# A change to a kernel

A Trainium2 kernel in Tile. Each change is traced through the code before it is run; then its result is given, and at the end why.

## The reference

~~~python
import numpy as np
import jax
import jax.numpy as jnp
def _softmax(x, axis=-1):
    return jax.nn.softmax(x, axis=axis)
def _gelu(x):
    return jax.nn.gelu(x, approximate=True)
def _silu(x):
    return jax.nn.silu(x)
def _sigmoid(x):
    return jax.nn.sigmoid(x)
def _layernorm(x, axis=-1, eps=1e-05):
    m = jnp.mean(x, axis=axis, keepdims=True)
    v = jnp.var(x, axis=axis, keepdims=True)
    return (x - m) / jnp.sqrt(v + eps)
def _scatter_add(tgt, idx, src, axis=0):
    return tgt.at[idx].add(src)
def _segment_sum(src, seg, n):
    return jax.ops.segment_sum(src, seg, n)
kernel_name = 'mk_gnn_resnorm_d2_gnn_r16_6e7d3a'
def setup_inputs(seed: int=0):
    np.random.seed(seed)
    _w = jnp.asarray
    def _rec_inputs():
        import jax
        import jax.numpy as jnp
        _gk = jax.random.key(seed)
        x = -0.0006008 + 1.001 * jax.random.normal(jax.random.fold_in(_gk, 1), (6250, 256), jnp.float32)
        src = jax.random.randint(jax.random.fold_in(_gk, 2), (100000,), 0, 6250, jnp.int32)
        dst = jnp.minimum((6250 * jax.random.uniform(jax.random.fold_in(_gk, 3), (100000,)) ** 2.0).astype(jnp.int32), 99999)
        _o = jnp.argsort(dst, stable=True)
        src = src[_o]
        dst = dst[_o]
        edge_attr_64 = -9.77346e-05 + 0.999888 * jax.random.normal(jax.random.fold_in(_gk, 12), (100000, 64), jnp.float32)
        return (x, src, dst, edge_attr_64)
    x, src, dst, edge_attr_64 = _rec_inputs()
    def _L0_gnn_setup():
        import jax, jax.numpy as jnp
        import numpy as np
        N_NODES = 625
        N_EDGES = 20000
        D = 256
        key = jax.random.key(seed)
        k1, k2, k3, k4, k5 = jax.random.split(key, 5)
        x = jax.random.normal(k1, (N_NODES, D), dtype=jnp.float32)
        src = jax.random.randint(k2, (N_EDGES,), 0, N_NODES, dtype=jnp.int32)
        dst = jax.random.randint(k3, (N_EDGES,), 0, N_NODES, dtype=jnp.int32)
        s = 1.0 / np.sqrt(D)
        theta_w = jax.random.uniform(k4, (D, D), jnp.float32, -s, s)
        theta_b = jnp.zeros((D,), jnp.float32)
        phi_w = jax.random.uniform(k5, (D, D), jnp.float32, -s, s)
        phi_b = jnp.zeros((D,), jnp.float32)
        return {'x': x, 'src': src, 'dst': dst, 'theta_w': theta_w, 'theta_b': theta_b, 'phi_w': phi_w, 'phi_b': phi_b}
    _L0_gnn_all = _L0_gnn_setup()
    _L0_gnn_in = {k: v for k, v in _L0_gnn_all.items() if k in ('theta_w', 'theta_b', 'phi_w', 'phi_b')}
    del _L0_gnn_all
    def _L1_gnn_setup():
        import jax, jax.numpy as jnp
        import numpy as np
        N_NODES = 3125
        N_EDGES = 50000
        FEAT = 256
        EDIM = 64
        OUT = 256
        key = jax.random.key(seed)
        ks = jax.random.split(key, 12)
        s_in = 1.0 / np.sqrt(FEAT)
        s_u = 1.0 / np.sqrt(OUT + EDIM)
        s_ro = 1.0 / np.sqrt(OUT)
        return {'x': jax.random.normal(ks[0], (N_NODES, FEAT), jnp.float32), 'he': jax.random.normal(ks[1], (N_EDGES, EDIM), jnp.float32), 'src': jax.random.randint(ks[2], (N_EDGES,), 0, N_NODES, jnp.int32), 'dst': jax.random.randint(ks[3], (N_EDGES,), 0, N_NODES, jnp.int32), 'W_in': jax.random.normal(ks[4], (FEAT, OUT), jnp.float32) * s_in, 'b_in': jnp.zeros((OUT,), jnp.float32), 'W_u0': jax.random.normal(ks[5], (OUT + EDIM, OUT), jnp.float32) * s_u, 'b_u0': jnp.zeros((OUT,), jnp.float32), 'W_u1': jax.random.normal(ks[6], (OUT + EDIM, OUT), jnp.float32) * s_u, 'b_u1': jnp.zeros((OUT,), jnp.float32), 'W_ro': jax.random.normal(ks[7], (OUT, OUT), jnp.float32) * s_ro, 'b_ro': jnp.zeros((OUT,), jnp.float32)}
    _L1_gnn_all = _L1_gnn_setup()
    _L1_gnn_in = {k: v for k, v in _L1_gnn_all.items() if k in ('W_in', 'b_in', 'W_u0', 'b_u0', 'W_u1', 'b_u1', 'W_ro', 'b_ro')}
    del _L1_gnn_all
    return {'x': x, 'src': src, 'dst': dst, 'edge_attr_64': edge_attr_64, 'L0_gnn_theta_w': _L0_gnn_in['theta_w'], 'L0_gnn_theta_b': _L0_gnn_in['theta_b'], 'L0_gnn_phi_w': _L0_gnn_in['phi_w'], 'L0_gnn_phi_b': _L0_gnn_in['phi_b'], 'L1_gnn_W_in': _L1_gnn_in['W_in'], 'L1_gnn_b_in': _L1_gnn_in['b_in'], 'L1_gnn_W_u0': _L1_gnn_in['W_u0'], 'L1_gnn_b_u0': _L1_gnn_in['b_u0'], 'L1_gnn_W_u1': _L1_gnn_in['W_u1'], 'L1_gnn_b_u1': _L1_gnn_in['b_u1'], 'L1_gnn_W_ro': _L1_gnn_in['W_ro'], 'L1_gnn_b_ro': _L1_gnn_in['b_ro']}
def reference(x, src, dst, edge_attr_64, L0_gnn_theta_w, L0_gnn_theta_b, L0_gnn_phi_w, L0_gnn_phi_b, L1_gnn_W_in, L1_gnn_b_in, L1_gnn_W_u0, L1_gnn_b_u0, L1_gnn_W_u1, L1_gnn_b_u1, L1_gnn_W_ro, L1_gnn_b_ro):
    import jax
    import jax.numpy as jnp
    def _L0_gnn_ref(x, src, dst, theta_w, theta_b, phi_w, phi_b):
        import jax, jax.numpy as jnp
        import numpy as np
        N_NODES = 625
        N_EDGES = 20000
        D = 256
        x_src = x[src]
        x_dst = x[dst]
        theta_x = (x_dst - x_src) @ theta_w.T + theta_b
        phi_x = x_src @ phi_w.T + phi_b
        e = jax.nn.relu(theta_x + phi_x)
        out = jax.ops.segment_max(e, dst, num_segments=x.shape[0])
        return jnp.where(jnp.isfinite(out), out, 0.0)
    def _L1_gnn_ref(x, he, src, dst, W_in, b_in, W_u0, b_u0, W_u1, b_u1, W_ro, b_ro):
        import jax, jax.numpy as jnp
        import numpy as np
        N_NODES = 3125
        N_EDGES = 50000
        FEAT = 256
        EDIM = 64
        OUT = 256
        n = x.shape[0]
        hv = x @ W_in + b_in
        deg = jax.ops.segment_sum(jnp.ones_like(dst, jnp.float32), dst, num_segments=n)
        has_in = (deg > 0)[:, None]
        for W, b in ((W_u0, b_u0), (W_u1, b_u1)):
            m = jnp.concatenate([hv[src], he], axis=-1)
            m = jax.nn.relu(m @ W + b)
            msg = jax.ops.segment_max(m, dst, num_segments=n)
            hv = jnp.where(has_in, msg + hv, hv)
        return jax.nn.relu(hv @ W_ro + b_ro)
    x = _layernorm(x + _L0_gnn_ref(x, src, dst, L0_gnn_theta_w, L0_gnn_theta_b, L0_gnn_phi_w, L0_gnn_phi_b), axis=-1)
    x = _layernorm(x + _L1_gnn_ref(x, edge_attr_64, src, dst, L1_gnn_W_in, L1_gnn_b_in, L1_gnn_W_u0, L1_gnn_b_u0, L1_gnn_W_u1, L1_gnn_b_u1, L1_gnn_W_ro, L1_gnn_b_ro), axis=-1)
    return x
_drawn_inputs = setup_inputs
def setup_inputs(seed=0):
    import zlib
    import numpy as np
    out = dict(_drawn_inputs(seed))
    spreads = {'L0_gnn_theta_b': (0.0, 0.1),
     'L0_gnn_phi_b': (0.0, 0.1),
     'L1_gnn_b_in': (0.0, 0.1),
     'L1_gnn_b_u0': (0.0, 0.1),
     'L1_gnn_b_u1': (0.0, 0.338),
     'L1_gnn_b_ro': (0.0, 0.315)}
    factors = {}
    for name, (base, spread) in spreads.items():
        noise = np.random.default_rng([zlib.crc32(name.encode()), seed]).standard_normal(out[name].shape)
        drawn = base * np.exp(spread * noise) if base else spread * noise
        out[name] = jnp.asarray(drawn.astype(out[name].dtype))
    for name, factor in factors.items():
        out[name] = (out[name] * factor).astype(out[name].dtype)
    return out
~~~

## The kernel

This version passes the check below. Parts that the changes do not touch are left out, as marked.

~~~python
from contextlib import ExitStack
import concourse.bass as bass
import concourse.tile as tile
from concourse import mybir
from concourse._compat import with_exitstack
from concourse.ap import dram_disjoint_views
F32 = mybir.dt.float32
BF16 = mybir.dt.bfloat16
I32 = mybir.dt.int32
AF = mybir.ActivationFunctionType
OP = mybir.AluOpType
AX = mybir.AxisListType
PSUM = bass.MemoryType.PSUM
DRAM = bass.MemoryType.DRAM
P = 128
N = 6250
D = 256
DE = 64
E = 100000
NT = 49
K = 8
GE = P * K
NG = -(-E // GE)
EP = NG * GE
STEPS = EP // P
W = DE + 2
# ... lines 27 to 40 stand in the diff
        return max(b for b in range(NB) if P * FIRST[b] <= max(p, 0))
    return near(P * t, -SLACK), near(P * (t + 1), SLACK)
SPAN = [span(t) for t in range(NT)]
@with_exitstack
def any_order(
    ctx: ExitStack, tc: tile.TileContext, x, xT, src, dst, he, th_wT, th_b, ph_wT, ph_b,
    w_in, b_in, w_u0, b_u0, w_u1, b_u1, w_ro, b_ro, out,
):
    nc = tc.nc
    const = ctx.enter_context(tc.tile_pool(name="any_const", bufs=1))
    dram = ctx.enter_context(tc.tile_pool(name="any_dram", bufs=1, space=DRAM))
    psum = ctx.enter_context(tc.tile_pool(name="any_psum", bufs=2, space=PSUM))
    jmp = const.tile([P, P], I32)
    nc.gpsimd.iota(jmp, pattern=[[1, P]], base=0, channel_multiplier=-1)
    ident = const.tile([P, P], F32)
    nc.vector.tensor_scalar(ident, jmp, 0.0, None, OP.is_equal)
    below = const.tile([P, P], F32)
    nc.vector.tensor_scalar(below, jmp, 0.0, None, OP.is_lt)
    above = const.tile([P, P], F32)
    nc.vector.tensor_scalar(above, jmp, 0.0, None, OP.is_gt)
    part_i = const.tile([P, 1], I32)
    nc.gpsimd.iota(part_i, pattern=[[0, 1]], base=0, channel_multiplier=1)
    part = const.tile([P, 1], F32)
    nc.vector.tensor_copy(part, part_i)
    col_i = const.tile([P, P], I32)
    nc.gpsimd.iota(col_i, pattern=[[1, P]], base=0, channel_multiplier=0)
    col = const.tile([P, P], BF16)
    nc.vector.tensor_copy(col, col_i)
    ones = const.tile([P, NT], F32)
    nc.vector.memset(ones, 1.0)
    eps = const.tile([P, 1], F32)
    nc.vector.memset(eps, EPS)
    low = const.tile([P, D], F32)
    nc.vector.memset(low, -BIG)
    rows = nc.dram_tensor("any_rows", [EP, W], F32, kind="Internal").ap()
    ways = dram_disjoint_views(rows, K)
    S = dram.tile([EP, D], F32, name="S_any")
    table = [dram.tile([N, D], F32, name=f"any_table{r}") for r in range(3)]
# ... lines 79 to 81 left out
    has = const.tile([P, NT], F32)
    end_i = const.tile([P, NT], I32)
    car_i = const.tile([P, NT], I32)
    lim = const.tile([P, STEPS], F32)
    lim2 = const.tile([P, P], F32)
    order = const.tile([P, STEPS, 2], I32)
    def height(t):
        return min(P, N - t * P)
    def broadcast(v, name):
        t = const.tile([P, D], F32, name=name)
        nc.scalar.dma_start(t, v.partition_broadcast(P))
        return t
    def weight(w, name):
        t = const.tile([P, 2, D], F32, name=name)
        nc.scalar.dma_start(t, w.rearrange("(k p) f -> p k f", p=P))
        return t
    tb = broadcast(th_b, "tb")
    pb = broadcast(ph_b, "pb")
    nc.vector.tensor_add(tb, tb, pb)
    bin_sb = broadcast(b_in, "bin_sb")
    bu = [broadcast(b_u0, "bu0"), broadcast(b_u1, "bu1")]
    bro = broadcast(b_ro, "bro")
    win_sb = weight(w_in, "win_sb")
    wu = [weight(w_u0[:D, :], "wu0"), weight(w_u1[:D, :], "wu1")]
    wro_sb = weight(w_ro, "wro_sb")
    thph = const.tile([P, 2, 2, D], F32)
# ... lines 108 to 111 left out
    for r, w in enumerate((w_u0, w_u1)):
        t = const.tile([P, 2, D], F32, name=f"whe{r}")
        nc.vector.memset(t, 0.0)
        for s in range(2):
            nc.scalar.dma_start(t[s * DE:(s + 1) * DE, s, :], w[D:, :])
        whe.append(t)
    with tc.tile_pool(name="any_sort1", bufs=1) as one, tc.tile_pool(name="any_sort", bufs=2) as pool:
        full = NG - 1
        rest = (E - full * GE) // K
        d_i = one.tile([P, NG, K], I32)
        s_i = one.tile([P, NG, K], I32)
        nc.vector.memset(d_i[:, full, :], PAD)
        nc.vector.memset(s_i[:, full, :], 0)
        for t, a in ((d_i, dst), (s_i, src)):
            nc.sync.dma_start(t[:, :full, :], a[:full * GE].rearrange("(g p j) -> p g j", p=P, j=K))
            nc.sync.dma_start(t[:rest, full, :], a[full * GE:].rearrange("(p j) -> p j", j=K))
        d_f = one.tile([P, NG * K], F32)
        nc.vector.tensor_copy(d_f, d_i.rearrange("p g j -> p (g j)"))
        bits = one.tile([P, NG * K], I32)
        lo = one.tile([P, NG * K], BF16)
        hi = one.tile([P, NG * K], BF16)
        nc.vector.tensor_scalar(bits, d_i.rearrange("p g j -> p (g j)"), P - 1, None, OP.bitwise_and)
        nc.vector.tensor_copy(lo, bits)
        nc.vector.tensor_scalar(bits, d_i.rearrange("p g j -> p (g j)"), 7, None, OP.arith_shift_right)
        nc.vector.tensor_copy(hi, bits)
        def one_hot(g):
            cut = slice(g * K, (g + 1) * K)
            ol = pool.tile([P, K, P], BF16, name="ol")
            nc.vector.tensor_tensor(ol, col.unsqueeze(1).to_broadcast([P, K, P]),
                                    lo[:, cut].unsqueeze(2).to_broadcast([P, K, P]), OP.is_equal)
            oh = pool.tile([P, K, NT], BF16, name="oh")
            nc.vector.tensor_tensor(oh, col[:, :NT].unsqueeze(1).to_broadcast([P, K, NT]),
                                    hi[:, cut].unsqueeze(2).to_broadcast([P, K, NT]), OP.is_equal)
            return ol, oh
        hist = psum.tile([P, 512], F32, tag="a", name="hist")
        for g in range(NG):
            ol, oh = one_hot(g)
            for j in range(K):
                nc.tensor.matmul(hist[:, :NT], ol[:, j, :], oh[:, j, :], start=(g == 0 and j == 0),
                                 stop=(g == NG - 1 and j == K - 1))
# ... lines 152 to 156 left out
        before = psum.tile([P, 512], F32, tag="a", name="before")
# ... lines 158 to 167 left out
        quot_i = one.tile([P, NT], I32)
        nc.vector.tensor_scalar(quot_i, end, 1.0 / STEPS, None, OP.mult)
# ... lines 170 to 173 left out
        nc.vector.scalar_tensor_tensor(over, owner, float(STEPS), end, OP.mult, OP.subtract)
        nc.vector.tensor_scalar(fix, over, 0.0, None, OP.is_gt)
        nc.vector.tensor_sub(owner, owner, fix)
        nc.vector.scalar_tensor_tensor(over, owner, float(STEPS), end, OP.mult, OP.subtract)
        nc.vector.tensor_scalar(fix, over, -float(STEPS), None, OP.is_le)
        nc.vector.tensor_add(owner, owner, fix)
        cross = one.tile([P, NT], F32)
        nc.vector.scalar_tensor_tensor(cross, owner, float(STEPS), start, OP.mult, OP.is_gt)
# ... lines 182 to 186 left out
        for g in range(NG):
            n = P if g < full else rest
            row = pool.tile([P, GE], I32, name="row")
            if g == full:
                nc.vector.memset(row, PAD)
            nc.sync.dma_start(row[:, :n * K], dst[g * GE:g * GE + n * K].partition_broadcast(P))
            line = pool.tile([P, K, W], F32, name="line", bufs=4)
            if g == full:
                nc.vector.memset(line[:, :, :DE], 0.0)
            nc.sync.dma_start(line[:n, :, :DE], he[g * GE:g * GE + n * K, :].rearrange("(p j) f -> p j f", j=K))
            line_i = line.bitcast(I32)
            nc.scalar.copy(line_i[:, :, DE], s_i[:, g, :])
            nc.scalar.copy(line_i[:, :, DE + 1], d_i[:, g, :])
            ol, oh = one_hot(g)
            row_lo = pool.tile([P, GE], I32, name="row_lo")
            nc.vector.tensor_scalar(row_lo, row, P - 1, None, OP.bitwise_and)
            olT = pool.tile([P, K, P], F32, name="olT")
            nc.vector.tensor_scalar(olT, row_lo.rearrange("p (q j) -> p j q", j=K), part, None, OP.is_equal)
            delta = psum.tile([P, 512], F32, tag="b", name="delta")
# ... lines 206 to 226 left out
            pos = pool.tile([P, K], I32, name="pos", bufs=4)
# ... lines 228 to 234 left out
        keep = one.tile([P, STEPS], F32)
# ... lines 236 to 242 left out
        nc.sync.dma_start(last[1:, :], rows_i.rearrange("(p s) w -> p s w", p=P)[:P - 1, STEPS - 1, DE + 1:])
        link = one.tile([P, 1], F32)
        nc.vector.tensor_tensor(link, last, order[:, 0, 1:2], OP.is_equal)
        nc.vector.tensor_mul(link, link, whole)
        nc.vector.tensor_scalar(link, link, 2.0 * BIG, -BIG, OP.mult, OP.add)
        link_p = psum.tile([P, 512], F32, tag="a", name="link_p")
        nc.tensor.transpose(link_p[:, :P], link.to_broadcast([P, P]), ident)
        nc.vector.tensor_copy(lim2, link_p[:, :P])
    node = ctx.enter_context(tc.tile_pool(name="any_node", bufs=1))
    x_sb = node.tile([P, NT, D], F32)
    h_sb = node.tile([P, NT, D], F32)
    early = ctx.enter_context(tc.tile_pool(name="any_early", bufs=1))
    for t in range(NT):
# ... lines 256 to 258 left out
        nc.scalar.dma_start(xt[:, :, :n], xT.rearrange("(k p) n -> p k n", p=P)[:, :, t * P:t * P + n])
        ps = psum.tile([P, 512], F32, tag="c", name="ps0", bufs=4)
        for k in range(2):
            nc.tensor.matmul(ps[:n, :], xt[:, k, :n], thph[:, k].rearrange("p a f -> p (a f)"),
                             start=(k == 0), stop=(k == 1))
        g0 = early.tile([P, D], F32, name="g", bufs=2)
        nc.scalar.copy(g0[:n], ps[:n, :D])
        nc.vector.tensor_add(h_sb[:n, t, :], ps[:n, D:], tb[:n])
        nc.scalar.dma_start(table[0][t * P:t * P + n, :], g0[:n])
    work = ctx.enter_context(tc.tile_pool(name="any_work", bufs=2))
    def edges(r):
        S_v = S.rearrange("(p s) f -> p s f", p=P)
        R_v = rows.rearrange("(p s) w -> p s w", p=P)
        prev = None
        for c in range(STEPS // K):
            run = work.tile([P, K, D], F32, name="run", bufs=2)
            for j in range(K):
                s = c * K + j
                nc.gpsimd.indirect_dma_start(
                    out=run[:, j, :], out_offset=None, in_=table[r],
                    in_offset=bass.IndirectOffsetOnAxis(ap=order[:, s, 0:1], axis=0))
            if r > 0:
                hr = work.tile([P, K, DE], F32, name="hr", bufs=3)
                nc.scalar.dma_start(hr, R_v[:, c * K:(c + 1) * K, :DE])
                hp = psum.tile([P, 512], F32, tag="a", name="hp")
                for q in range(K // 2):
                    nc.tensor.transpose(hp[:, q * P:(q + 1) * P], hr[:, 2 * q:2 * q + 2, :].rearrange("p s f -> p (s f)"), ident)
                hT = work.tile([P, K // 2, P], F32, name="hT")
                nc.scalar.copy(hT.rearrange("p q e -> p (q e)"), hp)
                for q in range(K // 2):
                    ps = psum.tile([P, 512], F32, tag="c", name="psh", bufs=4)
                    nc.tensor.matmul(ps, hT[:, q, :], whe[r - 1].rearrange("p s f -> p (s f)"),
                                     start=True, stop=True)
                    two = run[:, 2 * q:2 * q + 2, :].rearrange("p s f -> p (s f)")
                    nc.vector.tensor_add(two, two, ps)
            for j in range(K):
                s = c * K + j
                if s:
                    nc.vector.scalar_tensor_tensor(run[:, j, :], prev, lim[:, s:s + 1], run[:, j, :],
# ... lines 298 to 300 left out
        lp = psum.tile([P, 512], F32, tag="b", name="lp")
        for k in range(2):
            nc.tensor.transpose(lp[:, k * P:(k + 1) * P], prev[:, k * P:(k + 1) * P], ident)
        cT = work.tile([P, 2, P], F32, name="cT")
        for k in range(2):
            nc.vector.tensor_tensor_scan(cT[:, k, :], lim2, lp[:, k * P:(k + 1) * P], -BIG, OP.min, OP.max)
        cp = psum.tile([P, 512], F32, tag="b", name="cp")
        for k in range(2):
            nc.tensor.transpose(cp[:, k * P:(k + 1) * P], cT[:, k, :], ident)
        cs = work.tile([P, D], F32, name="cs")
        nc.vector.tensor_copy(cs, cp[:, :D])
        nc.sync.dma_start(carry[r][:P, :], cs)
    def best(r, t, n):
        m = work.tile([P, D], F32, name="m", bufs=3)
        nc.gpsimd.indirect_dma_start(out=m[:n], out_offset=None, in_=S,
                                     in_offset=bass.IndirectOffsetOnAxis(ap=end_i[:n, t:t + 1], axis=0))
        v = work.tile([P, D], F32, name="v", bufs=3)
# ... lines 318 to 321 left out
    def norm(dest, a, n):
        st = work.tile([P, nc.vector.BN_STATS_DIM], F32, name="st")
        nc.vector.bn_stats(st[:n], a)
        mv = work.tile([P, nc.vector.BN_AGGR_DIM], F32, name="mv")
        nc.vector.bn_aggr(mv[:n], st[:n])
        sd = work.tile([P, 1], F32, name="sd")
        nc.scalar.activation(sd[:n], mv[:n, 1:2], AF.Sqrt, bias=eps[:n])
        rs = work.tile([P, 1], F32, name="rs")
        nc.vector.reciprocal(rs[:n], sd[:n])
        nc.vector.tensor_scalar(dest, a, mv[:n, 0:1], rs[:n], OP.subtract, OP.mult)
    def project(a, n, w):
        tp = psum.tile([P, 512], F32, tag="b", name="tp")
        for k in range(2):
            nc.tensor.transpose(tp[:, k * P:k * P + n], a[:, k * P:(k + 1) * P], ident[:n, :n])
        aT = work.tile([P, 2, P], F32, name="aT", bufs=3)
        nc.scalar.copy(aT[:, :, :n], tp[:, :2 * P].rearrange("p (k e) -> p k e", k=2)[:, :, :n])
        ps = psum.tile([P, 512], F32, tag="c", name="psp", bufs=4)
        for k in range(2):
            nc.tensor.matmul(ps[:n, :D], aT[:, k, :n], w[:, k, :], start=(k == 0), stop=(k == 1))
        return ps[:n, :D]
    def to_table(r, t, n):
        ps = project(h_sb[:n, t, :], n, wu[r - 1])
        g1 = work.tile([P, D], F32, name="g", bufs=3)
        nc.vector.tensor_add(g1[:n], ps, bu[r - 1][:n])
        nc.scalar.dma_start(table[r][t * P:t * P + n, :], g1[:n])
    edges(0)
    for t in range(NT):
        n = height(t)
        m = best(0, t, n)
        nc.vector.tensor_add(m[:n], m[:n], h_sb[:n, t, :])
        nc.vector.tensor_scalar(m[:n], m[:n], 0.0, has[:n, t:t + 1], OP.max, OP.mult)
        nc.vector.tensor_add(m[:n], m[:n], x_sb[:n, t, :])
        norm(x_sb[:n, t, :], m[:n], n)
        ps = project(x_sb[:n, t, :], n, win_sb)
        nc.vector.tensor_add(h_sb[:n, t, :], ps, bin_sb[:n])
        to_table(1, t, n)
    for r in (1, 2):
        edges(r)
        for t in range(NT):
# ... lines 361 to 363 left out
            nc.vector.tensor_add(h_sb[:n, t, :], h_sb[:n, t, :], m[:n])
            if r == 1:
                to_table(2, t, n)
            else:
                ps = project(h_sb[:n, t, :], n, wro_sb)
                o = work.tile([P, D], F32, name="g", bufs=3)
                nc.vector.tensor_add(o[:n], ps, bro[:n])
                nc.vector.scalar_tensor_tensor(o[:n], o[:n], 0.0, x_sb[:n, t, :], OP.max, OP.add)
                y = work.tile([P, D], F32, name="y")
                norm(y[:n], o[:n], n)
                nc.sync.dma_start(out[t * P:t * P + n, :], y[:n])
@with_exitstack
def gnn_kernel(
    ctx: ExitStack, tc: tile.TileContext, x, xT, src, dst, he, th_wT, th_b, ph_wT, ph_b,
    w_in, b_in, w_u0, b_u0, w_u1, b_u1, w_ro, b_ro, pos, heT, xTn, xn, w_inT, out,
):
    nc = tc.nc
    const = ctx.enter_context(tc.tile_pool(name="const", bufs=1))
    dram = ctx.enter_context(tc.tile_pool(name="dram", bufs=1, space=DRAM))
    table = [dram.tile([ROWS, D], F32, name=f"table{r}") for r in range(3)]
    jmp = const.tile([P, P], I32)
    nc.gpsimd.iota(jmp, pattern=[[1, P]], base=0, channel_multiplier=-1)
    ident = const.tile([P, P], F32)
    nc.vector.tensor_scalar(ident, jmp, 0.0, None, OP.is_equal)
    above = const.tile([P, P], F32)
    nc.vector.tensor_scalar(above, jmp, 0.0, None, OP.is_gt)
    every = const.tile([P, P], F32)
    nc.vector.memset(every, 1.0)
    col_i = const.tile([P, P], I32)
    nc.gpsimd.iota(col_i, pattern=[[1, P]], base=0, channel_multiplier=0)
    col = const.tile([P, P], BF16)
    nc.vector.tensor_copy(col, col_i)
    col_f = const.tile([P, P], F32)
    nc.vector.tensor_copy(col_f, col_i)
    floor = const.tile([1, NB], F32)
    nc.vector.memset(floor, 0.0)
    ceil = const.tile([1, NB], F32)
    nc.vector.memset(ceil, float(PAD))
    for b in range(1, NB):
        done = [t for t in range(NT) if SPAN[t][1] < b]
        ahead = [t for t in range(NT) if SPAN[t][0] >= b]
        if done:
            nc.vector.memset(floor[:, b:b + 1], float(P * (done[-1] + 1)))
        if ahead:
# ... lines 408 to 439 stand in the diff
            out_of = pro.tile([1, 2, NB], F32, name="out_of", bufs=1)
            nc.vector.tensor_tensor(out_of[:, 0, :], fd[0:1, :], floor, OP.is_lt)
            nc.vector.tensor_tensor(out_of[:, 1, :], fd[0:1, :], ceil, OP.is_gt)
            bad = pro.tile([1, 1], F32, name="bad", bufs=1)
            nc.vector.tensor_reduce(bad, out_of.rearrange("p a b -> p (a b)"), AX.X, OP.max)
            nc.vector.tensor_max(downs[0:1, :], downs[0:1, :], bad)
# ... lines 446 to 452 stand in the diff
                "p (b s) -> p b s", s=BLOCKS[0]), AX.X, OP.min)
# ... lines 454 to 460 stand in the diff
            nc.vector.tensor_copy(hi, bits)
        turn = 0
        for g, xg in enumerate(parts):
            g0 = pro.tile([P, PART, D], F32, name="g0", bufs=3)
            for i in range(0, PART, 2):
                w = min(2, PART - i)
                ps = pps.tile([P, 512], F32, name="ps0")
                for q in range(w):
                    for k in range(2):
                        nc.tensor.matmul(ps[:, q * D:(q + 1) * D], xg[:, k, (i + q) * P:(i + q + 1) * P], wd[:, k, :],
                                         start=(k == 0), stop=(k == 1))
                put = g0[:, i:i + w, :].rearrange("p a f -> p (a f)")
                (nc.scalar.copy if turn % 2 else nc.vector.tensor_copy)(put, ps[:, :w * D])
                turn += 1
            nc.sync.dma_start(table[0][g * PART * P:(g + 1) * PART * P, :].rearrange("(a p) f -> p a f", p=P), g0)
# ... lines 476 to 478 left out
    with tc.If(bad > 0) as cmp:
        any_order(tc, x, xT, src, dst, he, th_wT, th_b, ph_wT, ph_b, w_in, b_in, w_u0, b_u0, w_u1, b_u1,
# ... lines 481 to 483 left out
@with_exitstack
def in_order(ctx: ExitStack, tc: tile.TileContext, g):
    nc = tc.nc
    table, ident, above, every, col, col_f = (g[n] for n in ("table", "ident", "above", "every", "col", "col_f"))
    whole, lim, lo, hi, s_s, fd, pd, ld, nd = (g[n] for n in ("whole", "lim", "lo", "hi", "s_s", "fd", "pd", "ld", "nd"))
    heT, xTn, xn, out = (g[n] for n in ("heT", "xTn", "xn", "out"))
    ctx.enter_context(tc.manual_schedule())
# ... lines 491 to 497 stand in the diff
    end_i = one.tile([P, NT], I32, name="end_i")
    eps = one.tile([P, 1], F32, name="eps")
    nc.vector.memset(eps, EPS)
    ones = one.tile([P, NT], F32, name="ones")
    nc.vector.memset(ones, 1.0)
    def weight(w, name):
        t = one.tile([P, 2, D], F32, name=name)
        nc.scalar.dma_start(t, w.rearrange("(k p) f -> p k f", p=P))
        return t
    def line(v, name):
        t = one.tile([1, D], F32, name=name)
        nc.scalar.dma_start(t, v.rearrange("(o f) -> o f", o=1))
        return t
    th = weight(g["th_wT"], "th")
    tb, pb = line(g["th_b"], "tb"), line(g["ph_b"], "pb")
    wcat = one.tile([P, 2, 2 * D], F32, name="wcat")
# ... lines 514 to 524 stand in the diff
    bro = line(g["b_ro"], "bro")
    whe = []
    for r, w in enumerate((g["w_u0"], g["w_u1"])):
        t = one.tile([P, 2, D], F32, name=f"whe{r}")
        nc.vector.memset(t, 0.0)
        for s in range(2):
            nc.scalar.dma_start(t[s * DE:(s + 1) * DE, s, :], w[D:, :])
        whe.append(t)
    link = one.tile([P, NB], F32, name="link")
# ... lines 534 to 537 left out
    nid = one.tile([P, NB], F32, name="nid")
    def lanes():
        goes = one.tile([P, NB], F32, name="goes")
        nc.vector.tensor_tensor(goes, ld, nd, OP.is_equal)
        nc.vector.tensor_mul(goes, goes, whole)
        nc.vector.tensor_scalar(goes, goes, -1.0, 1.0, OP.mult, OP.add)
        cross = one.tile([P, NB], F32, name="cross")
        nc.vector.tensor_tensor(cross, fd, pd, OP.is_equal)
        nc.vector.tensor_mul(goes, goes, cross)
        nc.vector.scalar_tensor_tensor(nid, fd, 1.0, goes, OP.add, OP.mult)
        nc.vector.tensor_scalar(nid, nid, -1.0, None, OP.add)
    def fuse(i):
        ps = psum.tile([P, 512], F32, tag="pr", name="fuse_p")
        for k in range(2):
# ... lines 552 to 574 stand in the diff
        nc.vector.tensor_copy(cnt, hist[:, :NT])
        ps = psum.tile([P, 512], F32, tag="pr", name="sums")
        nc.tensor.matmul(ps[:, :NT], above, cnt, start=True, stop=True)
        nc.tensor.matmul(ps[:, 64:64 + NT], every, cnt, start=True, stop=True)
        sums.append(ps)
        nc.vector.tensor_scalar(has, cnt, 0.0, None, OP.is_gt)
    def ends_b():
        lower, total = sums[0][:, :NT], sums[0][:, 64:64 + NT]
# ... lines 583 to 588 left out
    def stats(a, name):
        st = work.tile([P, nc.vector.BN_STATS_DIM], F32, name="st")
        nc.vector.bn_stats(st, a)
        mv = work.tile([P, nc.vector.BN_AGGR_DIM], F32, name="mv", bufs=4)
        nc.vector.bn_aggr(mv, st)
        sd = work.tile([P, 1], F32, name="sd", bufs=4)
        nc.scalar.activation(sd, mv[:, 1:2], AF.Sqrt, bias=eps)
        return mv, sd
    def norm(dest, a, mv, sd):
        nc.vector.reciprocal(sd, sd)
        nc.vector.tensor_scalar(dest, a, mv[:, 0:1], sd, OP.subtract, OP.mult)
    def turned(a):
        tp = psum.tile([P, 512], F32, tag="tp", name="tp")
        for k in range(2):
            nc.tensor.transpose(tp[:, k * P:(k + 1) * P], a[:, k * P:(k + 1) * P], ident)
        aT = work.tile([P, 2, P], F32, name="aT")
        nc.scalar.copy(aT.rearrange("p k e -> p (k e)"), tp[:, :2 * P])
        return aT
# ... lines 607 to 614 stand in the diff
        def at(slot, f, *a):
            tasks.setdefault(slot, []).append((f, a))
        S_w, S_r = S[r]
        carried_in = []
        pending = []
        def sources(s):
            if s % K == 0:
                runs[s // K] = work.tile([P, K, D], F32, name="run", bufs=4)
            nc.gpsimd.indirect_dma_start(
                out=runs[s // K][:, s % K, :], out_offset=None, in_=table[r],
                in_offset=bass.IndirectOffsetOnAxis(ap=s_s[:, s:s + 1], axis=0))
        def features(c):
            hT[c] = work.tile([P, K // 2, P], F32, name="hT", bufs=4)
            nc.scalar.dma_start(hT[c].rearrange("p q e -> p (q e)"), heT[c])
        def pair(i):
            c, q = divmod(i, K // 2)
            hp[i] = psum.tile([P, 512], F32, tag="he", name="hp")
# ... lines 632 to 634 left out
        def over_lanes(b, last):
            lp = psum.tile([P, 512], F32, tag="tp", name="lp")
            nc.tensor.transpose(lp[:, 2 * P:3 * P], link[:, b:b + 1].to_broadcast([P, P]), ident)
            lim2 = work.tile([P, P], F32, name="lim2")
            nc.scalar.copy(lim2, lp[:, 2 * P:3 * P])
            for k in range(2):
                nc.tensor.transpose(lp[:, k * P:(k + 1) * P], last[:, k * P:(k + 1) * P], ident)
            to, of = cT[b % 2], cT[(b + 1) % 2]
            def scan():
                for k in range(2):
                    nc.vector.tensor_tensor_scan(to[:, k, 1:], lim2, lp[:, k * P:(k + 1) * P],
                                                 of[:, k, P:] if b else 0.0, OP.min, OP.max)
                if b:
                    nc.scalar.copy(to[:, :, 0:1], of[:, :, P:])
                else:
                    nc.vector.memset(to[:, :, 0:1], 0.0)
            def back():
                cp = psum.tile([P, 512], F32, tag="tp", name="cp")
                for k in range(2):
                    nc.tensor.transpose(cp[:, k * P:(k + 1) * P], to[:, k, :P], ident)
                carried_in.append(b)
                nc.scalar.copy(cs[:, b % KEPT, :D], cp[:, :D])
            at(FIRST[b] + BLOCKS[b], scan)
            at(FIRST[b] + BLOCKS[b] + 1, back)
        def node(t, g, b):
# ... lines 660 to 662 left out
            def rows():
                o["m"] = work.tile([P, D], F32, name="m", bufs=7)
                i = nc.gpsimd.indirect_dma_start(
                    out=o["m"], out_offset=None, in_=S_r[:P * (FIRST[SPAN[t][1]] + BLOCKS[SPAN[t][1]]), :],
                    in_offset=bass.IndirectOffsetOnAxis(ap=end_i[:, t:t + 1], axis=0))
                for w in pending:
                    tc.add_manual_dep(i.ins, w.ins.name, mybir.DependencyInfo(
                        mybir.DependencyClass.Sync, mybir.DependencyReason.DATA), reason="rows of S")
                pending.clear()
            def picks():
                o["pick"] = []
                for blk in range(SPAN[t][0], SPAN[t][1] + 1):
                    p = work.tile([P, P], F32, name="pick", bufs=4)
                    nc.vector.tensor_scalar(p, col_f, nid[:, blk:blk + 1], float(-P * t), OP.subtract, OP.is_equal)
                    o["pick"].append((blk, p))
            def carried():
                assert max(carried_in) - SPAN[t][0] < KEPT
                o["v"] = psum.tile([P, 512], F32, tag="v", name="v")
# ... lines 681 to 697 stand in the diff
            def first_d():
                o["mv"] = stats(o["m"], "m")
            def first_e():
# ... lines 701 to 712 stand in the diff
            def next_b():
                nc.vector.tensor_add(h_sb[:, t, :], h_sb[:, t, :], o["m"])
                o["aT"] = turned(h_sb[:, t, :])
            def next_c():
                o["ps"] = times(o["aT"], wu1 if r == 1 else wro, bu1 if r == 1 else bro, D)
# ... lines 718 to 745 stand in the diff
            at(8, lanes)
            for i in range(2):
                at(10 + i, fuse, i)
            at(12, fuse_b)
            for i in range(NT // PART):
                at(14 + 8 * i, lambda i=i: nc.sync.dma_start(x_sb[:, i * PART:(i + 1) * PART, :],
                                                             xn[:, i * PART:(i + 1) * PART, :]))
            for c in range(NG):
                at(3 * c + 4, count, c)
            begin = 3 * NG + 6
            at(begin - 2, ends_a)
            at(begin - 1, ends_b)
        gap = (4, 4, 6)[r]
# ... lines 759 to 771 stand in the diff
            c, j = divmod(s, K)
            if r > 0:
                if s == 0:
                    for i in range(4):
                        features(i)
                    pair(0)
# ... lines 778 to 784 stand in the diff
            cur = runs[c][:, j, :]
# ... lines 786 to 795 stand in the diff
            for f, a in tasks.pop(s, ()):
                f(*a)
        while tasks:
            for f, a in tasks.pop(min(tasks)):
                f(*a)
    for r in range(3):
        sweep(r)
def kernel(x, src, dst, edge_attr_64, L0_gnn_theta_w, L0_gnn_theta_b, L0_gnn_phi_w, L0_gnn_phi_b,
           L1_gnn_W_in, L1_gnn_b_in, L1_gnn_W_u0, L1_gnn_b_u0, L1_gnn_W_u1, L1_gnn_b_u1,
           L1_gnn_W_ro, L1_gnn_b_ro):
    import numpy as np
    import concourse.bacc as bacc
# ... lines 808 to 814 stand in the diff
    d, p, s = laid(dst, PAD), laid(dst, PAD, -1), laid(src, 0)
    flat = np.concatenate([b.reshape(-1) for b in d])
    nxt = np.concatenate([flat[1:], np.full(1, -1, flat.dtype)])
    edge = [np.stack([b[:, 0] for b in d], 1), np.stack([b[:, 0] for b in p], 1), np.stack([b[:, -1] for b in d], 1),
# ... lines 819 to 825 stand in the diff
        ("theta_wT", np.asarray(L0_gnn_theta_w).T), ("theta_b", L0_gnn_theta_b),
        ("phi_wT", np.asarray(L0_gnn_phi_w).T), ("phi_b", L0_gnn_phi_b),
        ("W_in", L1_gnn_W_in), ("b_in", L1_gnn_b_in), ("W_u0", L1_gnn_W_u0), ("b_u0", L1_gnn_b_u0),
        ("W_u1", L1_gnn_W_u1), ("b_u1", L1_gnn_b_u1), ("W_ro", L1_gnn_W_ro), ("b_ro", L1_gnn_b_ro),
        ("pos", pos), ("heT", heT), ("xTn", xn.T.reshape(2, P, ROWS).transpose(1, 0, 2)),
        ("xn", xn.reshape(NT, P, D).transpose(1, 0, 2)), ("W_inT", np.asarray(L1_gnn_W_in).T),
    ]
    nc = bacc.Bacc("TRN2", target_bir_lowering=False, num_devices=1)
    arrays, args = {}, []
    for name, a in given:
        a = np.ascontiguousarray(a)
        arrays[f"in_{name}"] = a
        args.append(nc.dram_tensor(f"in_{name}", a.shape, mybir.dt.from_np(a.dtype), kind="ExternalInput").ap())
    args.append(nc.dram_tensor("out", (N, D), F32, kind="ExternalOutput").ap())
# ... lines 840 to 843 left out
~~~

## The check

Each version is built for the chip and then run in the instruction-level simulator with its race detector on. The run must end, and the outputs must be finite and agree with the reference within bounds. A version can fail by a data race, a semaphore race, a deadlock, NaN or inf, wrong values, a read of memory that it has not written, or a refusal by the build. The simulator fills memory that was never written with NaN and refuses most reads of bytes that still belong to an earlier tile. Tile gives a tile its slot at its first write; tiles of one tag take their slots in the order in which the code first writes them, while other ready work may be reordered; a deadlock over slots is found when the kernel is built.

## Change 1, to the kernel above

~~~diff
--- before.py
+++ after.py
@@ -27,14 +27,16 @@
 PAD = P * NT - 1
 BIG = 1.7e38
 EPS = 1e-5
-BLOCKS = [56] * 12 + [48, 32, 16, 16]
+BLOCKS = [56] * 12 + [48, 32, 16, 8, 6]
 NB = len(BLOCKS)
+FS = sum(BLOCKS)
+FE = P * FS
 FIRST = [sum(BLOCKS[:b]) for b in range(NB)]
 PART = 7
 ROWS = P * NT
 AHEAD = 2 * K
 KEPT = 7
-SLACK = 950
+SLACK = 600
 def span(t):
     def near(n, off):
         p = E * (min(n, N) / N) ** 0.5 + off
@@ -408,32 +410,32 @@
             nc.vector.memset(ceil[:, b:b + 1], float(P * ahead[0] - 1))
     ends_sb = const.tile([P, 4, NB], I32)
     fd, pd, ld, nd = (ends_sb[:, i, :] for i in range(4))
-    s_s = const.tile([P, STEPS], I32)
+    s_s = const.tile([P, FS], I32)
     whole = const.tile([P, NB], F32)
-    lim = const.tile([P, STEPS], F32)
+    lim = const.tile([P, FS], F32)
     breaks = const.tile([P, 1], I32)
-    lo = const.tile([P, STEPS], BF16)
-    hi = const.tile([P, STEPS], BF16)
+    lo = const.tile([P, FS], BF16)
+    hi = const.tile([P, FS], BF16)
     with tc.manual_schedule(), tc.tile_pool(name="pro", bufs=2) as pro, \
             tc.tile_pool(name="pro_ps", bufs=4, space=PSUM) as pps:
         wd = pro.tile([P, 2, D], F32, name="wd", bufs=1)
         wt = pro.tile([P, 2, D], F32, name="wt", bufs=1)
         nc.scalar.dma_start(wd, ph_wT.rearrange("(k p) f -> p k f", p=P))
         nc.scalar.dma_start(wt, th_wT.rearrange("(k p) f -> p k f", p=P))
-        dp = pro.tile([P, 2 * STEPS], I32, name="dp", bufs=1)
-        d_s, p_s = dp[:, :STEPS], dp[:, STEPS:]
+        dp = pro.tile([P, 2 * FS], I32, name="dp", bufs=1)
+        d_s, p_s = dp[:, :FS], dp[:, FS:]
         parts = []
         for g in range(NT // PART):
             xg = pro.tile([P, 2, PART * P], F32, name="xg", bufs=NT // PART)
             nc.sync.dma_start(xg, xTn[:, :, g * PART * P:(g + 1) * PART * P])
             parts.append(xg)
             if g == 0:
-                nc.sync.dma_start(dp, pos[:, 4 * NB:4 * NB + 2 * STEPS])
+                nc.sync.dma_start(dp, pos[:, 4 * NB:4 * NB + 2 * FS])
                 nc.sync.dma_start(ends_sb.rearrange("p a b -> p (a b)"), pos[:, :4 * NB])
-        nc.sync.dma_start(s_s, pos[:, 4 * NB + 2 * STEPS:])
+        nc.sync.dma_start(s_s, pos[:, 4 * NB + 2 * FS:])
         nc.vector.tensor_sub(wd, wd, wt)
         def check():
-            down = pro.tile([P, STEPS], F32, name="down", bufs=1)
+            down = pro.tile([P, FS], F32, name="down", bufs=1)
             nc.vector.tensor_tensor(down, p_s, d_s, OP.is_gt)
             downs = pro.tile([P, 1], F32, name="downs", bufs=1)
             nc.vector.tensor_reduce(downs, down, AX.X, OP.max)
@@ -446,7 +448,7 @@
             breaks_p = pps.tile([P, 512], F32, name="breaks_p", bufs=1)
             nc.tensor.matmul(breaks_p[:, :1], every, downs, start=True, stop=True)
             nc.vector.tensor_copy(breaks, breaks_p[:, :1])
-            keep = pro.tile([P, STEPS], F32, name="down", bufs=1)
+            keep = pro.tile([P, FS], F32, name="down", bufs=1)
             nc.vector.tensor_tensor(keep, p_s, d_s, OP.is_equal)
             alike = BLOCKS.count(BLOCKS[0])
             nc.vector.tensor_reduce(whole[:, :alike], keep[:, :alike * BLOCKS[0]].rearrange(
@@ -454,7 +456,7 @@
             for b in range(alike, NB):
                 nc.vector.tensor_reduce(whole[:, b:b + 1], keep[:, FIRST[b]:FIRST[b] + BLOCKS[b]], AX.X, OP.min)
             nc.vector.tensor_scalar(lim, keep, 2.0 * BIG, -BIG, OP.mult, OP.add)
-            bits = pro.tile([P, STEPS], I32, name="bits", bufs=1)
+            bits = pro.tile([P, FS], I32, name="bits", bufs=1)
             nc.vector.tensor_scalar(bits, d_s, P - 1, None, OP.bitwise_and)
             nc.vector.tensor_copy(lo, bits)
             nc.vector.tensor_scalar(bits, d_s, 7, None, OP.arith_shift_right)
@@ -491,7 +493,7 @@
     one = ctx.enter_context(tc.tile_pool(name="one", bufs=1))
     work = ctx.enter_context(tc.tile_pool(name="work", bufs=2))
     psum = ctx.enter_context(tc.tile_pool(name="psum", bufs=2, space=PSUM))
-    S = [dram_disjoint_views(nc.dram_tensor(f"S{r}", [EP, D], F32, kind="Internal").ap(), 2) for r in range(3)]
+    S = [dram_disjoint_views(nc.dram_tensor(f"S{r}", [FE, D], F32, kind="Internal").ap(), 2) for r in range(3)]
     x_sb = one.tile([P, NT, D], F32, name="x_sb")
     h_sb = one.tile([P, NT, D], F32, name="h_sb")
     has = one.tile([P, NT], F32, name="has")
@@ -514,11 +516,9 @@
     nc.scalar.dma_start(wcat[:, :, :D], g["w_in"].rearrange("(k p) f -> p k f", p=P))
     winT = weight(g["w_inT"], "winT")
     wu0 = weight(g["w_u0"][:D, :], "wu0")
-    bcat = one.tile([1, 2 * D], F32, name="bcat")
-    nc.scalar.dma_start(bcat[:, :D], g["b_in"].rearrange("(o f) -> o f", o=1))
     binT = one.tile([P, 2], F32, name="binT")
     nc.scalar.dma_start(binT, g["b_in"].rearrange("(k p) -> p k", p=P))
-    bu0 = line(g["b_u0"], "bu0")
+    b2 = line(g["b_u0"], "b2")
     wu1 = weight(g["w_u1"][:D, :], "wu1")
     bu1 = line(g["b_u1"], "bu1")
     wro = weight(g["w_ro"], "wro")
@@ -552,23 +552,25 @@
             nc.tensor.matmul(ps[:, :D], winT[:, k, i * P:(i + 1) * P], wu0[:, k, :], start=(k == 0), stop=(k == 1))
         nc.scalar.copy(wcat[:, i, D:], ps[:, :D])
     def fuse_b():
-        ps = psum.tile([P, 512], F32, tag="pr", name="fuse_p")
-        for k in range(2):
-            nc.tensor.matmul(ps[:1, :D], binT[:, k:k + 1], wu0[:, k, :], start=(k == 0), stop=(k == 1))
-        nc.vector.tensor_add(bcat[:, D:], ps[:1, :D], bu0)
+        for b, w in ((b2, wu0), (bu1, wu1), (bro, wro)):
+            ps = psum.tile([P, 512], F32, tag="pr", name="fuse_p")
+            for k in range(2):
+                nc.tensor.matmul(ps[:1, :D], binT[:, k:k + 1], w[:, k, :], start=(k == 0), stop=(k == 1))
+            nc.vector.tensor_add(b, b, ps[:1, :D])
         nc.vector.tensor_add(tb, tb, pb)
     hist = psum.tile([P, 512], F32, tag="v", name="hist")
     def count(c):
-        cut = slice(c * K, (c + 1) * K)
+        k = min(K, FS - c * K)
+        cut = slice(c * K, c * K + k)
         ol = work.tile([P, K, P], BF16, name="ol", bufs=1)
-        nc.vector.tensor_tensor(ol, col.unsqueeze(1).to_broadcast([P, K, P]),
-                                lo[:, cut].unsqueeze(2).to_broadcast([P, K, P]), OP.is_equal)
+        nc.vector.tensor_tensor(ol[:, :k, :], col.unsqueeze(1).to_broadcast([P, k, P]),
+                                lo[:, cut].unsqueeze(2).to_broadcast([P, k, P]), OP.is_equal)
         oh = work.tile([P, K, NT], BF16, name="oh", bufs=1)
-        nc.vector.tensor_tensor(oh, col[:, :NT].unsqueeze(1).to_broadcast([P, K, NT]),
-                                hi[:, cut].unsqueeze(2).to_broadcast([P, K, NT]), OP.is_equal)
-        for j in range(K):
+        nc.vector.tensor_tensor(oh[:, :k, :], col[:, :NT].unsqueeze(1).to_broadcast([P, k, NT]),
+                                hi[:, cut].unsqueeze(2).to_broadcast([P, k, NT]), OP.is_equal)
+        for j in range(k):
             nc.tensor.matmul(hist[:, :NT], ol[:, j, :], oh[:, j, :], start=(c == 0 and j == 0),
-                             stop=(c == NG - 1 and j == K - 1))
+                             stop=(c == NG - 1 and j == k - 1))
     cnt, incl, end = (one.tile([P, NT], F32, name=n) for n in ("cnt", "incl", "end"))
     sums = []
     def ends_a():
@@ -607,8 +609,9 @@
     def times(aT, w, b, n, tag="pr"):
         ps = psum.tile([P, 512], F32, tag=tag, name="prod")
         for k in range(2):
-            nc.tensor.matmul(ps[:, :n], aT[:, k, :], w[:, k, :], start=(k == 0), stop=False)
-        nc.tensor.matmul(ps[:, :n], every[0:1, :], b, start=False, stop=True)
+            nc.tensor.matmul(ps[:, :n], aT[:, k, :], w[:, k, :], start=(k == 0), stop=(k == 1 and b is None))
+        if b is not None:
+            nc.tensor.matmul(ps[:, :n], every[0:1, :], b, start=False, stop=True)
         return ps
     def sweep(r):
         tasks = {}
@@ -681,17 +684,19 @@
                 for blk, p in o["pick"]:
                     nc.tensor.matmul(o["v"][:, :N1], p, cs[:, blk % KEPT, :N1], start=(blk == SPAN[t][0]),
                                      stop=(blk == SPAN[t][1]))
-                if r == 0:
-                    o["h"] = times(o["xT"], th, tb, D, tag="he")
             def x_in():
                 o["xT"] = work.tile([P, 2, P], F32, name="xT", bufs=3)
                 nc.sync.dma_start(o["xT"], xTn[:, :, t * P:(t + 1) * P])
+            def theta():
+                o["h"] = times(o["xT"], th, tb, D, tag="he")
+            def theta_out():
+                nc.scalar.copy(h_sb[:, t, :], o["h"][:, :D])
             def first_a():
                 no = work.tile([P, 1], F32, name="no")
                 nc.vector.tensor_scalar(no, o["v"][:, D:D + 1], -1.0, BIG, OP.add, OP.mult)
                 nc.vector.scalar_tensor_tensor(o["m"], o["v"][:, :D], no, o["m"], OP.add, OP.max)
             def first_b():
-                nc.vector.tensor_add(o["m"], o["m"], o["h"][:, :D])
+                nc.vector.tensor_add(o["m"], o["m"], h_sb[:, t, :])
                 nc.scalar.activation(o["m"], o["m"], AF.Relu, scale=has[:, t:t + 1])
             def first_c():
                 nc.vector.tensor_add(o["m"], o["m"], x_sb[:, t, :])
@@ -701,12 +706,15 @@
                 norm(x_sb[:, t, :], o["m"], *o["mv"])
                 o["aT"] = turned(x_sb[:, t, :])
             def first_f():
-                o["ps"] = times(o["aT"], wcat, bcat, 2 * D)
+                o["g"] = times(o["aT"], wcat[:, :, D:], b2, D)
             def first_g():
+                o["ps"] = times(o["aT"], wcat[:, :, :D], None, D)
+            def first_h():
                 new = work.tile([P, D], F32, name="new", bufs=3)
-                nc.scalar.copy(new, o["ps"][:, D:])
+                nc.scalar.copy(new, o["g"][:, :D])
+                nc.scalar.dma_start(table[1][t * P:(t + 1) * P, :], new)
+            def first_i():
                 nc.scalar.copy(h_sb[:, t, :], o["ps"][:, :D])
-                nc.sync.dma_start(table[1][t * P:(t + 1) * P, :], new)
             def next_a():
                 nc.vector.tensor_max(o["m"], o["m"], o["v"][:, :D])
                 nc.scalar.activation(o["m"], o["m"], AF.Relu, scale=has[:, t:t + 1])
@@ -718,28 +726,31 @@
             def next_d():
                 new = work.tile([P, D], F32, name="new", bufs=3)
                 nc.scalar.copy(new, o["ps"][:, :D])
-                nc.sync.dma_start(table[2][t * P:(t + 1) * P, :], new)
+                nc.scalar.dma_start(table[2][t * P:(t + 1) * P, :], new)
             def last_d():
                 nc.vector.scalar_tensor_tensor(o["m"], o["ps"][:, :D], 0.0, x_sb[:, t, :], OP.max, OP.add)
             def last_e():
                 o["mv"] = stats(o["m"], "m")
             def last_f():
-                y = work.tile([P, D], F32, name="new", bufs=3)
-                norm(y, o["m"], *o["mv"])
-                nc.sync.dma_start(out[t * P:t * P + n, :], y[:n])
+                o["y"] = work.tile([P, D], F32, name="new", bufs=3)
+                norm(o["y"], o["m"], *o["mv"])
+            def last_g():
+                nc.scalar.dma_start(out[t * P:t * P + n, :], o["y"][:n])
             at(g, rows)
             if r == 0:
-                at(b - 12, x_in)
+                at(8 * t + 8, x_in)
+                at(8 * t + 20, theta)
+                at(8 * t + 21, theta_out)
             at(b - 3, picks)
             at(b - 2, carried)
             if r == 0:
                 for i, f in ((0, first_a), (1, first_b), (3, first_c), (4, first_d), (6, first_e), (7, first_f),
-                             (9, first_g)):
+                             (8, first_g), (9, first_h), (10, first_i)):
                     at(b + i, f)
             else:
                 for i, f in ((0, next_a), (2, next_b), (3, next_c)):
                     at(b + i, f)
-                for i, f in ((5, next_d),) if r == 1 else ((5, last_d), (6, last_e), (8, last_f)):
+                for i, f in ((5, next_d),) if r == 1 else ((5, last_d), (6, last_e), (8, last_f), (9, last_g)):
                     at(b + i, f)
         begin = 0
         if r == 0:
@@ -759,13 +770,13 @@
         b = 0
         for t in range(NT):
             e = max(FIRST[SPAN[t][1]] + BLOCKS[SPAN[t][1]], begin)
-            b = max(b + (gap if b < STEPS else 3), e + 4, min(e + AHEAD + 4, STEPS + 4))
+            b = max(b + (gap if b < FS else 3), e + 4, min(e + AHEAD + 4, FS + 4))
             node(t, max(e, b - AHEAD - 4), b)
         runs, hT, hp = {}, {}, {}
         prev = None
         blk = 0
-        for s in range(-AHEAD, STEPS):
-            if s + AHEAD < STEPS:
+        for s in range(-AHEAD, FS):
+            if s + AHEAD < FS:
                 sources(s + AHEAD)
             if s < 0:
                 continue
@@ -778,7 +789,7 @@
                 elif j == 0 and c + 3 < NG:
                     features(c + 3)
                 if s % 2 == 0:
-                    if s + 2 < STEPS:
+                    if s + 2 < FS:
                         pair(s // 2 + 1)
                     two = runs[c][:, j:j + 2, :].rearrange("p s f -> p (s f)")
                     nc.vector.tensor_add(two, two, hp.pop(s // 2))
@@ -786,10 +797,11 @@
             if s > FIRST[blk]:
                 nc.vector.scalar_tensor_tensor(cur, prev, lim[:, s:s + 1], cur, OP.min, OP.max)
             prev = cur
-            if j == K - 1:
-                size = BLOCKS[blk]
-                to = S_w[P * FIRST[blk]:P * (FIRST[blk] + size), :].rearrange("(p s) f -> p s f", p=P)
-                pending.append(nc.sync.dma_start(to[:, s - FIRST[blk] - j:s - FIRST[blk] + 1, :], runs.pop(c)))
+            if j == K - 1 or s in (FS - 3, FS - 1):
+                k = 2 if s == FS - 1 else j + 1
+                to = S_w[P * FIRST[blk]:P * (FIRST[blk] + BLOCKS[blk]), :].rearrange("(p s) f -> p s f", p=P)
+                at_ = s + 1 - k - FIRST[blk]
+                pending.append(nc.sync.dma_start(to[:, at_:at_ + k, :], runs[c][:, j + 1 - k:j + 1, :]))
             if s == FIRST[blk] + BLOCKS[blk] - 1:
                 over_lanes(blk, prev)
                 blk += 1
@@ -808,7 +820,7 @@
     from concourse.bass_utils import run_bass_kernel_spmd
     def laid(a, pad, first=None):
         a = np.asarray(a)
-        a = np.concatenate([a, np.full((EP - E,) + a.shape[1:], pad, a.dtype)])
+        a = np.concatenate([a, np.full((FE - E,) + a.shape[1:], pad, a.dtype)])
         if first is not None:
             a = np.concatenate([np.full(1, first, a.dtype), a[:-1]])
         return [a[P * f:P * (f + n)].reshape((P, n) + a.shape[1:]) for f, n in zip(FIRST, BLOCKS)]
@@ -819,7 +831,8 @@
             np.stack([nxt[P * f:P * (f + n)].reshape(P, n)[:, -1] for f, n in zip(FIRST, BLOCKS)], 1)]
     pos = np.concatenate(edge + [np.concatenate(a, 1) for a in (d, p, s)], 1).astype(np.int32)
     heT = np.concatenate(laid(edge_attr_64, 0), 1)
-    heT = heT.reshape(P, STEPS // K, K // 2, 2 * DE).transpose(1, 3, 2, 0).reshape(STEPS // K, P, K // 2 * P)
+    heT = np.pad(heT, ((0, 0), (0, NG * K - FS), (0, 0)))
+    heT = heT.reshape(P, NG, K // 2, 2 * DE).transpose(1, 3, 2, 0).reshape(NG, P, K // 2 * P)
     xn = np.concatenate([np.asarray(x), np.zeros((ROWS - N, D), np.float32)])
     given = [
         ("x", x), ("xT", np.asarray(x).T), ("src", src), ("dst", dst), ("he", edge_attr_64),
~~~

### Trace

1. The diff in order:
- `BLOCKS` ends 48, 32, 16, 8, 6; `FS` and `FE` are new; `SLACK` drops to 600.
- `s_s`, `lim`, `lo`, `hi`, `down`, `keep` and `bits` get width FS, `dp` gets 2 * FS, and the `pos` offsets follow.
- `S` has FE rows. `bcat` goes; `b2` holds b_u0.
- `fuse_b` folds b_in into three biases (tag "pr").
- `count` takes a short last group.
- `times` accepts `b=None`.
- `theta` (tag "he") and `theta_out` write `h_sb` early.
- `first_f` to `first_i` use two "pr" tiles.
- Table and output stores move to the scalar queue, and `last_g` is new.
- The step loop runs to FS, and the node loop's formula for `b` uses FS. The store of a run splits at FS-3 and FS-1.
- On the host, `laid` pads to FE and `heT` is padded to NG*K steps.

2. Sizes. 12·56=672, then 720, 752, 768, 776, 782. FS=782, FE=100096 ≥ 100000, with 96 pad edges. NB=17, NG=98, NG*K=784. `pos` has 4·17+3·782 columns: four edge arrays, then d, p, s. The kernel cuts at 4*NB and 4*NB+2*FS, which is the same layout. `alike` is 12, and the other blocks are reduced one by one, the last being 776:782.

3. Does the last group index past 782? In `count(97)`, k=min(8,6)=6 and cut=776:782. Matmuls use j 0..5 of `ol` and `oh`, and stop falls at j=5. Unwritten columns 6 and 7 are not read. It runs at slot 295; `ends_a` is at 298.

4. Stores of S. At s=7, j=7, k=8, at_=0. At s=775 (c=96, block 15), k=8, at_=775+1-8-768=0. At s=779 (c=97, j=3), k=4, at_=0, run columns 0:4. At s=781 (j=5), k=2, at_=4, columns 4:6. Block 16 has six steps, so each row is stored once. All other block sizes are multiples of 8. The remaining vector writes touch columns 4:6 while the first store reads 0:4, so they are disjoint.

5. Features. `heT` becomes [P,784,64], then 98 groups of 4 pairs. The last `pair` is issued at s=778 and is number 390 (c=97, q=2). At s=780 none is issued and number 390 is popped. The gathers fill run 97 columns 0..5, and no reader takes 6 or 7.

6. Spans with 600. Does a narrower span miss rows? The spread of a sorted position is at most sqrt(100000/4)=158, so 600 is 3.8 of these. `out_of` against `floor` and `ceil` sends a violation to `any_order`, which keeps EP and its own arrays. At the tail, t=46 has span (14,15), t=47 (14,16), t=48 (15,16). Block 16 has floor 6016 against an expected first node near 6166. Block 15 has ceil 6143 against about 6040. The pads of node 6271 end at row FE-1, inside `S`. At most three blocks per node fit `pick`'s four slots.

7. The assertion on `KEPT`. Sweep 0 begins at 300. Node 0 has b=320 and `carried` at 318; backs so far fall at 57, 113, 169, 225, 281, so max is 4 and 4-0<7. Node 8 starts in block 5 when max is 5 or 6. Later `carried` is near e+18, where even the short tail blocks leave max at most 16 with starts at 12 or above. The assertion holds. `back(16)` is at 783; nodes 47 and 48 carry later than that.

8. Lifetimes of `m` (7 slots). Sweep 0: nodes 40..48 get b=772, 776, 780, 784, 787, 790, 793, 796, 799. `rows(48)` is at max(782,779)=782 and needs the slot of m(41), last read by `first_e` at 776+6=782. Node 41 was registered first, so it comes first in that slot.
Sweep 2: node 41 has b=778 and `last_f` reads m at 786, but `rows(48)` is issued at 782. Is that a cycle? Pool waits on Vector; the last `sources` was issued at s=765, and rows(42..47) precede rows(48). Nothing Vector needs before `last_f(41)` comes from a Pool instruction behind rows(48), so the wait ends. The old tail had this shape too: 784 against 786.

9. `rows` and pending stores. `rows(46)` at slot 776 reads `S_r[:P*776]`, after the store from s=775 joined `pending`. `rows(47)` at 782 adds dependencies on both tail stores. Block 16's stores lie above P*776, so they do not touch what rows(46) reads. `rows(48)` follows on the same queue.

10. Early theta. `x_in(t)` is at 8t+8, `theta` at 8t+20, so at most two `xT` are live of three. `tb` gets `pb` at slot 12; theta(0) runs at 20. `theta_out(t)` at 8t+21 against `first_b(t)` at no earlier than 321+4t: for t=48, 405 against far later. `first_i` overwrites `h_sb` at b+10, after `first_b` at b+1. "he" has no other user in sweep 0. `first_b` now has both inputs in SBUF at partition 0.

11. "pr" slots. Node t holds `g` from b+7 to b+9 and `ps` from b+8 to b+10. With gap 3, the next `first_f` is at b+10, after `first_h` freed one; its `first_g` at b+11 follows `first_i`. In `fuse_b` each tile is consumed by the add before the next but one. The add has one PSUM input. Banks: pr, v, tp, he at two each is 8.

12. Algebra. `h_sb` now holds hv-b_in. Table 1 uses b_in@W_u0+b_u0, table 2 (hv-b_in)@W_u1+b_in@W_u1+b_u1, and the readout likewise with W_ro. `next_b` only adds messages. `b2`, `bu1` and `bro` are loaded by `line` and finished at slot 12, long before `first_f`. With `b=None`, stop is set at k=1.

13. Moved stores. `first_h`, `next_d` and `last_g` issue DMAs on the scalar queue. The Trainium skill's DMA page says queue order is not completion, so the next sweep's gathers need a semaphore. `table[r]` is a tracked tile from the `dram` pool, written by slice and read whole, and that dependency supplies it. `new` has three slots; `last_g` reads y one slot after it is written.

14. Short blocks in `over_lanes`. Block 15: lp at 775, scan 776, back 777; block 16: 781, 782, 783. `cT[1]` is read by back(15) before scan(16) uses it as `of`. The pair stays consistent.

15. Weighing. Nothing found fails. The riskiest new access is the split tail store with its gather: `at_ = s + 1 - k - FIRST[blk]` gives 0:4 and 4:6, and `pending` orders rows(47). The hidden lines (583-588, 632-634) remain a small doubt. The forecast is a pass.

Verdict before the run: it passes the check (chance of passing: 88 in 100).

### Result

The version passed the check.

## Why change 1 passed

A near version produced NaN or inf:

~~~text
NonfiniteError: S0 has 7680 nan elements, 23.4375% of the runs that the gather moves
~~~

From that version to this one:

~~~diff
--- before.py
+++ after.py
@@ -798,6 +798,6 @@
                 nc.vector.scalar_tensor_tensor(cur, prev, lim[:, s:s + 1], cur, OP.min, OP.max)
             prev = cur
-            if j == K - 1 or s >= FS - 4 and s % 2:
-                k = 2 if s > FS - 4 else j + 1
+            if j == K - 1 or s in (FS - 3, FS - 1):
+                k = 2 if s == FS - 1 else j + 1
                 to = S_w[P * FIRST[blk]:P * (FIRST[blk] + BLOCKS[blk]), :].rearrange("(p s) f -> p s f", p=P)
                 at_ = s + 1 - k - FIRST[blk]
~~~

`FS` = 782 leaves group 97 with six steps, 776 to 781, so `j == K - 1` never fires there and two special stores must cover all six. `s in (FS - 3, FS - 1)` fires at 779 and 781. `k = 2 if s == FS - 1 else j + 1` gives 4 at 779 (`j` = 3), where `at_` = 0, and 2 at 781, where `at_` = 4. Steps 0:4 and 4:6 of block 16 are each stored once.

The near version fires at the same two steps, but `k = 2 if s > FS - 4` compares with 778, so 779 also takes 2. It stores only 2:4 and 4:6. Steps 776 and 777 of `S` are never written: 2·128 = 256 rows.

The message fits: 7680 / 0.234375 = 32768 = 128·256, one node tile's gather, and 7680 / 256 = 30 missing rows. The gather is likely that of node tile 48, since tile 47's last edges are expected near row 99148, below block 16's first row 99328.

The rule is the checker's statement that never-written memory holds NaN, together with the code's indices. Order is kept by `tc.add_manual_dep` over `pending`: the gather of tile 47, at slot 782, takes both tail stores, and that of tile 48 follows it on Pool.

The trace in hindsight. The forecast was right. Step 4 decided it, with the exact ranges that the near version breaks; steps 9 and 15 tie them to the gather. Step 7 is false in "Later `carried` is near e+18": by step 8's own list node 43 has b = 784 and e = 752, so `carried` is at 782 = e+30. The assertion still holds, because `back(16)` is at 783, the largest block is 15 and node 43 starts in block 13. Step 13 rested on a guess that the builder orders `table[r]` writes before the next sweep's gathers. The pass settles that for the simulator, as it does the slot wait of step 8 and the left-out lines named in step 15. It settles nothing about the chip.

To carry over. When a step count stops being a multiple of the group size, list every partial store's trigger step, length and destination offset, and check that together they cover each step of the short group before a gather reads it.
